# A change to a kernel

A Trainium2 kernel in Tile. Each change is traced through the code before it is run; then its result is given, and at the end why.

## The inputs

From the reference program:

~~~python
kernel_name = 'mk_xattn_seq_d4_seqx_r4_b829f0'
~~~

The reference program's inputs, by name, type and shape:

~~~text
x: float32 [8, 100, 512]
ctx_2048: float32 [8, 361, 512]
mask_Bx1xSxS2_ff0: float32 [8, 1, 100, 361]
L0_xattn_Wq: float32 [512, 512]
L0_xattn_bq: float32 [512]
L0_xattn_Wk: float32 [512, 128]
L0_xattn_bk: float32 [128]
L0_xattn_Wv: float32 [512, 128]
L0_xattn_bv: float32 [128]
L0_xattn_Wo: float32 [512, 512]
L0_xattn_bo: float32 [512]
L0_xattn_gamma: float32 [512]
L0_xattn_beta: float32 [512]
L1_xattn_ln1_w: float32 [512]
L1_xattn_ln1_b: float32 [512]
L1_xattn_ln2_w: float32 [512]
L1_xattn_ln2_b: float32 [512]
L1_xattn_maa_x: float32 [512]
L1_xattn_maa_w: float32 [512]
L1_xattn_maa_k: float32 [512]
L1_xattn_maa_v: float32 [512]
L1_xattn_maa_r: float32 [512]
L1_xattn_maa_g: float32 [512]
L1_xattn_maa_w1: float32 [512, 160]
L1_xattn_maa_w2: float32 [5, 32, 512]
L1_xattn_time_decay: float32 [512]
L1_xattn_decay_w1: float32 [512, 64]
L1_xattn_decay_w2: float32 [64, 512]
L1_xattn_faaaa: float32 [32, 16, 1]
L1_xattn_Wr: float32 [512, 512]
L1_xattn_Wk: float32 [512, 512]
L1_xattn_Wv: float32 [512, 512]
L1_xattn_Wg: float32 [512, 512]
L1_xattn_Wo: float32 [512, 512]
L1_xattn_gn_w: float32 [512]
L1_xattn_gn_b: float32 [512]
L1_xattn_fmaa_k: float32 [512]
L1_xattn_fmaa_r: float32 [512]
L1_xattn_fWk: float32 [512, 512]
L1_xattn_fWr: float32 [512, 512]
L1_xattn_fWv: float32 [512, 512]
L2_xattn_w_q: float32 [512, 512]
L2_xattn_w_k: float32 [512, 512]
L2_xattn_w_v: float32 [512, 512]
L2_xattn_w_o: float32 [512, 512]
L2_xattn_alpha: float32 []
L3_xattn_ln1_scale: float32 [512]
L3_xattn_ln1_offset: float32 [512]
L3_xattn_wq1: float32 [512, 2048]
L3_xattn_bq1: float32 [2048]
L3_xattn_wk1: float32 [512, 2048]
L3_xattn_bk1: float32 [2048]
L3_xattn_wv1: float32 [512, 2048]
L3_xattn_bv1: float32 [2048]
L3_xattn_wo1: float32 [2048, 512]
L3_xattn_bo1: float32 [512]
L3_xattn_bias_k1: float32 [1, 1, 16, 128]
L3_xattn_bias_v1: float32 [1, 1, 16, 128]
L3_xattn_ln2_scale: float32 [512]
L3_xattn_ln2_offset: float32 [512]
L3_xattn_wq2: float32 [512, 2048]
L3_xattn_bq2: float32 [2048]
L3_xattn_wk2: float32 [512, 2048]
L3_xattn_bk2: float32 [2048]
L3_xattn_wv2: float32 [512, 2048]
L3_xattn_bv2: float32 [2048]
L3_xattn_wo2: float32 [2048, 512]
L3_xattn_bo2: float32 [512]
L3_xattn_bias_k2: float32 [1, 1, 16, 128]
L3_xattn_bias_v2: float32 [1, 1, 16, 128]
L3_xattn_ln_mlp_scale: float32 [512]
L3_xattn_ln_mlp_offset: float32 [512]
L3_xattn_w_fc1: float32 [512, 2048]
L3_xattn_b_fc1: float32 [2048]
L3_xattn_w_fc2: float32 [2048, 512]
L3_xattn_b_fc2: float32 [512]
~~~

## The kernel

This version passes the check below. Parts that the changes do not touch are left out, as marked.

~~~python
from contextlib import ExitStack
import numpy as np
import concourse.bass as bass
import concourse.tile as tile
from concourse import mybir
from concourse._compat import with_exitstack
from concourse.masks import make_identity
F32 = mybir.dt.float32
AF = mybir.ActivationFunctionType
ALU = mybir.AluOpType
AX = mybir.AxisListType
PSUM = bass.MemoryType.PSUM
P = 128
B, L, C, S = 8, 100, 512, 361
T = B * L
NC = C // P
HB = B // 2
HT = HB * L
BLK = ((0, 128), (128, 128), (256, S - 256))
KB = 121
FLT_MAX = 3.4028234663852886e38
PV = [
# ... lines 23 to 33 left out
PV_AT, PV_N = {}, 0
# ... lines 35 to 37 left out
RV = [
# ... lines 39 to 41 left out
RV_AT, RV_N = {}, 0
# ... lines 43 to 46 left out
def kernel_body(ctx: ExitStack, tc: tile.TileContext, d: dict, out: bass.AP):
    nc = tc.nc
    const = ctx.enter_context(tc.tile_pool(name="const", bufs=1))
    xpool = ctx.enter_context(tc.tile_pool(name="xres", bufs=1))
    ident = const.tile([P, P], F32, tag="ident", name="ident")
    make_identity(nc, ident)
    pv = const.tile([P, PV_N], F32, tag="pv", name="pv")
    nc.sync.dma_start(out=pv, in_=d["pvec"])
    eps6 = const.tile([P, 1], F32, tag="eps6", name="eps6")
    nc.vector.memset(eps6, 1e-6)
    eps5 = const.tile([P, 1], F32, tag="eps5", name="eps5")
    nc.vector.memset(eps5, 1e-5)
    alpha = const.tile([P, 1], F32, tag="alpha", name="alpha")
    mv = const.tile([L, B, 2], F32, tag="mv", name="mv")
    rstd = const.tile([L, B], F32, tag="rstd", name="rstd")
    def col(name, c):
        at = PV_AT[name] + c
        return pv[:, at : at + 1]
    def row_bcast(dst, name, parts, lo=0, n=None):
        at, size = RV_AT[name]
        n = size if n is None else n
        nc.sync.dma_start(out=dst, in_=d["rvec"][0:1, at + lo : at + lo + n].to_broadcast([parts, n]))
    row_bcast(alpha, "L2_xattn_alpha", P)
    x = [xpool.tile([L, C], F32, tag=f"x{b}", name=f"x{b}") for b in range(B)]
    def load(pool, name, k, n, tag, lo=None):
        t = pool.tile([P, k, n], F32, tag=tag, name=tag)
        src = d[name] if lo is None else d[name][:, lo : lo + n]
        nc.sync.dma_start(out=t, in_=src.rearrange("(c p) n -> p c n", p=P))
        return t
    def mm_sum(dst, pairs):
        for i, (lt, r) in enumerate(pairs):
            nc.tensor.matmul(dst, lhsT=lt, rhs=r, start=(i == 0), stop=(i == len(pairs) - 1))
    def stats(pool, b, into=None):
        st = pool.tile([L, 6], F32, tag="bnst", name="bnst")
        nc.vector.bn_stats(st, x[b])
        nc.vector.bn_aggr((mv if into is None else into)[:, b, :], st)
    def finish_stats(eps):
        nc.scalar.activation(rstd, mv[:, :, 1], AF.Sqrt, bias=eps[:L], scale=1.0)
        nc.vector.reciprocal(rstd, rstd)
    def normalized(dst, b):
        nc.vector.tensor_scalar(
            dst, x[b], mv[:, b, 0:1], rstd[:, b : b + 1], ALU.subtract, ALU.mult
        )
    def to_channels(dst, rows, psum, tag, scale=None, offset=None):
        for h in range(2):
            tiles = [rows(b) for b in range(h * HB, (h + 1) * HB)]
            for c in range(NC):
                pt = psum.tile([P, 512], F32, tag=tag, name="pt")
                for i, t in enumerate(tiles):
                    nc.tensor.transpose(pt[:, i * L : (i + 1) * L], t[:, c * P : (c + 1) * P], ident[:L, :L])
                o = dst[:, c, h * HT : (h + 1) * HT]
                if scale is None:
                    nc.scalar.copy(o, pt[:, :HT])
                else:
                    nc.scalar.activation(o, pt[:, :HT], AF.Identity, scale=col(scale, c), bias=col(offset, c))
    def layer_norm_half(dst, h, pool, psum, tag, scale, offset, bufs=2):
# ... lines 103 to 108 left out
        for i, b in enumerate(bs):
            t = pool.tile([L, C], F32, tag="xhat", name="xhat", bufs=bufs)
            normalized(t, b)
            pt = psum.tile([P, 512], F32, tag=tag, name="pt")
# ... lines 113 to 119 left out
    def layer_norm_channels(dst, pool, psum, tag, scale, offset):
        for b in range(B):
            stats(pool, b)
        finish_stats(eps5)
        def rows(b):
            t = pool.tile([L, C], F32, tag="xhat", name="xhat", bufs=4)
            normalized(t, b)
            return t
        to_channels(dst, rows, psum, tag, scale, offset)
    def transpose_probs(psum, pool, pr, n2):
        pt = psum.tile([P, 512], F32, tag="tp", name="pt")
        for k, n in enumerate((128, 128, n2)):
            nc.tensor.transpose(pt[:n, k * L : (k + 1) * L], pr[:, k * 128 : k * 128 + n], ident[:L, :L])
        at = pool.tile([P, 3, L], F32, tag="probT", name="probT")
        nc.vector.tensor_copy(at[:, 0:2, :].rearrange("p k l -> p (k l)"), pt[:, : 2 * L])
        nc.scalar.copy(at[:n2, 2, :], pt[:n2, 2 * L : 3 * L])
        return at
    NH = 16
    prep = ctx.enter_context(tc.tile_pool(name="prep", bufs=1))
    def prepare(layer, tmp):
        wx = prep.tile([P, NC, NH], F32, tag=f"wx{layer}", name="wx")
        for h in range(NH):
            wq = tmp.tile([P, NC, P], F32, tag="wqx", name="wqx")
            nc.sync.dma_start(out=wq, in_=d[f"L3_xattn_wq{layer}"][h])
            kb = tmp.tile([P, 2, P], F32, tag="kb", name="kb")
# ... lines 145 to 151 left out
        hv = tmp.tile([NH, 3, P], F32, tag="hv", name="hv")
# ... lines 153 to 155 left out
        ch = prep.tile([NH, 1], F32, tag=f"ch{layer}", name="ch")
        nc.vector.tensor_reduce(ch, hv[:, 0], AX.X, ALU.add)
        dv = prep.tile([P, NH], F32, tag=f"dv{layer}", name="dv")
        at, bt = PV_AT[f"L3_xattn_bias_v{layer}"], PV_AT[f"L3_xattn_bv{layer}"]
# ... lines 160 to 163 left out
    folded = ctx.enter_context(tc.tile_pool(name="folded", bufs=1, space=bass.MemoryType.DRAM))
    carry = wctx.enter_context(tc.tile_pool(name="carry", bufs=1))
    mv1 = const.tile([L, B, 2], F32, tag="mv1", name="mv1")
    rstd1 = const.tile([L, B], F32, tag="rstd1", name="rstd1")
    groups = ((0, 1, 2, 3), (4, 5, 6), (7,))
    wpool = wctx.enter_context(tc.tile_pool(name="w", bufs=4))
    with ExitStack() as es:
        p1 = es.enter_context(tc.tile_pool(name="l0_1", bufs=1))
        p2 = es.enter_context(tc.tile_pool(name="l0_2", bufs=2))
        p4 = es.enter_context(tc.tile_pool(name="l0_4", bufs=4))
        ps = es.enter_context(tc.tile_pool(name="l0_ps", bufs=2, space=PSUM))
        NPAIR, PROWS, QR = 4, 800, 115
        row_tiles = [(r, min(QR, PROWS - r)) for r in range(0, PROWS, QR)]
        HV = 17
        keys3 = (0, KB, S - KB)
        wk = load(p1, "L0_xattn_Wk", NC, P, "wk")
        qmask = p1.tile([P, 2], F32, tag="qmask", name="qmask")
        nc.sync.dma_start(out=qmask, in_=d["qmask"])
        kT = p1.tile([P, B, S], F32, tag="kT", name="kT")
        v = p1.tile([KB, B, 3, 8 * HV + 16], F32, tag="v", name="v")
        nc.gpsimd.memset(v, 1.0)
        qb = p1.tile([P, 4, 2], F32, tag="qb", name="qb")
# ... lines 186 to 190 left out
        def evict0(o, i):
            turn0[0] += 1
            if turn0[0] % 2:
                nc.scalar.copy(o, i)
            else:
                nc.vector.tensor_copy(o, i)
        def keys_values(b):
            cx = p2.tile([P, NC, S], F32, tag="cx", name="cx")
# ... lines 199 to 202 left out
            if b == 0:
                wq = load(wpool, "L0_xattn_Wq", NC, C, "w")
                xT = carry.tile([P, NC, T], F32, tag="xa", name="xT")
                nc.sync.dma_start(out=xT, in_=d["xT"].rearrange("(c p) t -> p c t", p=P))
                wv = load(p1, "L0_xattn_Wv", NC, P, "wv")
                bv = p1.tile([P, P], F32, tag="bv", name="bv")
                row_bcast(bv, "L0_xattn_bv", P)
            if b == 1:
# ... lines 211 to 213 left out
                bo = p1.tile([L, C], F32, tag="bo", name="bo")
                row_bcast(bo, "L0_xattn_bo", L)
                gamma = p1.tile([L, C], F32, tag="gamma", name="gamma")
                row_bcast(gamma, "L0_xattn_gamma", L)
                beta = p1.tile([L, C], F32, tag="beta", name="beta")
                row_bcast(beta, "L0_xattn_beta", L)
            pk = ps.tile([P, 512], F32, tag="av", name="pk")
# ... lines 221 to 223 left out
            pw = ps.tile([P, 512], F32, tag="av", name="pw")
# ... lines 225 to 234 left out
        def queries(b, qz):
            for g in range(4):
                if g == 2:
                    yield
                pq = ps.tile([P, 512], F32, tag="av", name="pq")
# ... lines 240 to 250 left out
        def masks(b):
            tiles = []
            for r0, n in row_tiles:
                mk = p2.tile([QR, S], F32, tag="mask", name="mask", bufs=6)
# ... lines 255 to 263 left out
        def scores(b, t, qz):
            r0, n = row_tiles[t]
            banks = []
            for p in range(NPAIR):
                ch = slice(32 * p, 32 * p + 32)
                sc = ps.tile([P, 512], F32, tag="sc", name="sc", bufs=4)
# ... lines 270 to 276 left out
        def softmaxed(t, sc, mk):
            n = row_tiles[t][1]
            pr = p4.tile([QR, S], F32, tag="pr", name="pr", bufs=6)
            nm = p4.tile([QR, 1], F32, tag="nm", name="nm", bufs=6)
            nc.vector.tensor_tensor_reduce(
                out=pr[:n], in0=sc[:n, :S], in1=mk[t][:n], scale=-1.0, scalar=FLT_MAX,
                op0=ALU.add, op1=ALU.min, accum_out=nm[:n],
            )
            nc.scalar.activation(pr[:n], pr[:n], AF.Exp, bias=nm[:n], scale=-1.0)
            return pr
        def turned(t, p, pr, at):
            r0, n = row_tiles[t]
            pt = ps.tile([P, 512], F32, tag="tp", name="pt")
            for k, lo in enumerate(keys3):
                nc.tensor.transpose(pt[:KB, k * n : (k + 1) * n], pr[:n, lo : lo + KB], ident[:n, :n])
            turn0[0] = p
            evict0(at[:, :, r0 : r0 + n], pt[:KB, : 3 * n].rearrange("p (k r) -> p k r", r=n))
        def finish(bs):
            cols = slice(bs[0], bs[-1] + 1)
            nc.scalar.activation(rstd[:, cols], mv[:, cols, 1], AF.Sqrt, bias=eps6[:L], scale=1.0)
            nc.vector.reciprocal(rstd[:, cols], rstd[:, cols])
            for b in bs:
                yield
                nc.vector.scalar_tensor_tensor(x[b], x[b], mv[:, b, 0:1], gamma, ALU.subtract, ALU.mult)
                nc.vector.scalar_tensor_tensor(x[b], x[b], rstd[:, b : b + 1], beta, ALU.mult, ALU.add)
                stats(p2, b, mv1)
            nc.scalar.activation(rstd1[:, cols], mv1[:, cols, 1], AF.Sqrt, bias=eps5[:L], scale=1.0)
            nc.vector.reciprocal(rstd1[:, cols], rstd1[:, cols])
        def values(b, par, ats, y):
            av = ps.tile([P, 512], F32, tag="av", name="av")
# ... lines 307 to 313 left out
            ac = p2.tile([P, HT], F32, tag="ac", name="ac", bufs=1)
            evict0(ac, av[:, :HT])
            yield
            pt = ps.tile([P, 512], F32, tag="av", name="pty")
# ... lines 318 to 320 left out
            rs = p2.tile([L, 4, NPAIR], F32, tag="rs", name="rs")
# ... lines 322 to 329 left out
            pt = ps.tile([P, 512], F32, tag="av", name="pty")
            for c in range(NC):
                nc.tensor.transpose(pt[:, c * L : (c + 1) * L], y[:, c * P : (c + 1) * P], ident[:L, :L])
            yT = p2.tile([P, NC, L], F32, tag="yT", name="yT", bufs=1)
            nc.scalar.copy(yT.rearrange("p c l -> p (c l)"), pt[:, :HT])
            yield
            po = ps.tile([P, 512], F32, tag="av", name="po")
# ... lines 337 to 344 left out
        def fold(left, right, dst):
            a, b_ = load(wpool, left, NC, C, "w"), load(wpool, right, NC, C, "w")
            for c in range(NC):
                pt = ps.tile([P, 512], F32, tag="av", name="pf")
                mm_sum(pt, [(a[:, i, c * P : (c + 1) * P], b_[:, i, :]) for i in range(NC)])
                t = p2.tile([P, C], F32, tag="fo", name="fo", bufs=1)
                nc.scalar.copy(t, pt)
                nc.sync.dma_start(out=dst[:, c, :], in_=t)
                yield
        wqk_d = folded.tile([P, NC, C], F32, tag="wqk", name="wqk_d")
        wvo_d = folded.tile([P, NC, C], F32, tag="wvo", name="wvo_d")
        folding = iter(())
        def advance():
            for g in list(steps):
                try:
                    next(g)
                except StopIteration:
                    steps.remove(g)
        def start(gen):
            steps.append(gen)
        def whole(gen):
            for _ in gen:
                pass
        def new_queries(b):
            qzs[b] = p2.tile([P, 2, 2, 4, L], F32, tag="qz", name="qz")
            return queries(b, qzs[b])
        ordered = {mybir.EngineType.PE, mybir.EngineType.DVE, mybir.EngineType.Activation}
        with tc.manual_schedule(engines=ordered):
# ... lines 373 to 375 left out
            for b in range(B):
                mk = masks(b)
                ats = [p2.tile([KB, 3, PROWS], F32, tag="at", name="at", bufs=6) for _ in range(NPAIR)]
                y = p2.tile([L, C], F32, tag="y", name="y", bufs=1)
# ... lines 380 to 408 left out
    UB, UT = 2, 2 * L
    with ExitStack() as es:
        p1 = es.enter_context(tc.tile_pool(name="l1_1", bufs=1))
        pb = es.enter_context(tc.tile_pool(name="l1_2", bufs=2))
        ps = es.enter_context(tc.tile_pool(name="l1_ps", bufs=3, space=PSUM))
        def const_tile(name, shape, src=None):
            t = p1.tile(shape, F32, tag=name, name=name)
            nc.sync.dma_start(out=t, in_=d[name] if src is None else src)
            return t
        wts = {j: load(wpool, f"L1_xattn_W{j}", NC, C, "w") for j in "kv"}
# ... lines 419 to 421 left out
        w2b = const_tile("w2b", [32, C], d["L1_xattn_maa_w2"][128:160])
        dw1 = load(p1, "L1_xattn_decay_w1", NC, 64, "dw1")
        dw2 = const_tile("dw2", [64, C], d["L1_xattn_decay_w2"])
# ... lines 425 to 431 left out
        wfk = load(p1, "L1_xattn_fWk", NC, C, "wfk")
        wfr = load(p1, "L1_xattn_fWr", NC, C, "wfr")
        wfv = load(p1, "L1_xattn_fWv", NC, C, "wfv")
        xa = carry.tile([P, NC, T], F32, tag="xa", name="xa")
        def bank(name="pm"):
            return ps.tile([P, 512], F32, tag="m", name=name)
        def four(name="four"):
            return ps.tile([P, 4, 512], F32, tag="sp", name=name, bufs=1)
        def two(t):
            return t[:, : 2 * UT].rearrange("p (c t) -> p c t", c=2)
        def wide(name, bufs=5):
            return pb.tile([P, NC, UT], F32, tag="mix", name=name, bufs=bufs)
        def split(t):
            return t.rearrange("p c (b l) -> p c b l", l=L)
        def normed(u, means, rs, scale, offset):
            us = slice(u * UT, (u + 1) * UT)
            pair = [bank("pn") for _ in range(2)]
            for i in range(UB):
                b = u * UB + i
                t = carry.tile([L, C], F32, tag="xhat", name="xhat", bufs=2)
                nc.vector.tensor_scalar(t, x[b], means[:, b, 0:1], rs[:, b : b + 1], ALU.subtract, ALU.mult)
                for c in range(NC):
                    at = (c % 2) * UT + i * L
                    nc.tensor.transpose(pair[c // 2][:, at : at + L], t[:, c * P : (c + 1) * P], ident[:L, :L])
            for c in range(NC):
                nc.scalar.activation(
                    xa[:, c, us], two(pair[c // 2])[:, c % 2], AF.Identity, scale=col(scale, c), bias=col(offset, c)
                )
            return xa[:, :, us]
        def shifted(u, xu, which):
            sx = pb.tile([P, NC, UT], F32, tag="sx", name="sx")
            s4, d4 = split(xu), split(sx)
            nc.gpsimd.tensor_tensor(d4[:, :, :, 1:L], s4[:, :, :, 0 : L - 1], s4[:, :, :, 1:L], ALU.subtract)
            nc.gpsimd.tensor_tensor(
                d4[:, :, :, 0], first[:, which, :, u * UB : (u + 1) * UB], s4[:, :, :, 0], ALU.subtract
            )
            return sx
        def mixed_by(sx, xu, name):
            m = wide("mix")
            for c in range(NC):
                nc.vector.scalar_tensor_tensor(m[:, c], sx[:, c], col(name, c), xu[:, c], ALU.mult, ALU.add)
            return m
        def through(w, m, evict_to):
            for h in range(2):
                pp = bank("pp")
                for i in range(2):
                    c = 2 * h + i
                    mm_sum(two(pp)[:, i], [(w[:, k, c * P : (c + 1) * P], m[:, k]) for k in range(NC)])
                evict_to(slice(2 * h, 2 * h + 2), two(pp))
        def prescan(u):
            xu = normed(u, mv1, rstd1, "L1_xattn_ln1_w", "L1_xattn_ln1_b")
            sx = shifted(u, xu, 1)
            m = mixed_by(sx, xu, "L1_xattn_maa_x")
            pt = bank("pt")
            for lo, n in ((0, 128), (128, 32)):
                at = lo // 128 * UT
                mm_sum(pt[:n, at : at + UT], [(w1[:, c, lo : lo + n], m[:, c]) for c in range(NC)])
            ta = pb.tile([P, UT], F32, tag="ta", name="ta")
            tb = pb.tile([32, UT], F32, tag="tb", name="tb")
            nc.scalar.activation(ta, pt[:, :UT], AF.Tanh)
            nc.scalar.activation(tb, pt[:32, UT : 2 * UT], AF.Tanh)
            mixes = {j: wide("mix") for j in "wkvr"}
            for h in range(2):
# ... lines 495 to 509 left out
            for which in "wkvr":
                nc.gpsimd.tensor_tensor(mixes[which], mixes[which], xu, ALU.add)
            wT = pb.tile([P, NC, UB, L], F32, tag="wT", name="wT")
            nc.gpsimd.memset(wT[:, :, :, 0:1], 0.0)
            pd = bank("pd")
            mm_sum(pd[:64, :UT], [(dw1[:, c], mixes["w"][:, c]) for c in range(NC)])
            dt = pb.tile([64, UT], F32, tag="dt", name="dt", bufs=1)
            nc.scalar.activation(dt, pd[:64, :UT], AF.Tanh)
            e = wide("e")
            for h in range(2):
                pw = bank("pw")
                for i in range(2):
                    c = 2 * h + i
                    nc.tensor.matmul(
                        two(pw)[:, i], lhsT=dw2[:, c * P : (c + 1) * P], rhs=dt, start=True, stop=True
                    )
                for i in range(2):
                    c = 2 * h + i
                    nc.scalar.activation(
                        e[:, c], two(pw)[:, i], AF.Exp, bias=col("L1_xattn_time_decay", c), scale=1.0
                    )
            nc.scalar.activation(wT[:, :, :, 1:L], split(e)[:, :, :, 0 : L - 1], AF.Exp, scale=-1.0)
            out = {"w": wT}
            for which in "vkr":
                t = pb.tile([P, NC, UT], F32, tag=which, name=which)
                through(wts[which], mixes[which], lambda cs, pp: nc.scalar.copy(t[:, cs], pp))
                out[which] = t
            mg = wide("mix")
            for h in range(2):
                pm = bank("pmg")
                for i in range(2):
                    c = 2 * h + i
                    nc.tensor.matmul(
                        two(pm)[:, i], lhsT=w2b[:, c * P : (c + 1) * P], rhs=tb, start=True, stop=True
                    )
                for i in range(2):
                    c = 2 * h + i
                    nc.vector.scalar_tensor_tensor(
                        mg[:, c], two(pm)[:, i], col("L1_xattn_maa_g", c), sx[:, c], ALU.add, ALU.mult
                    )
            nc.gpsimd.tensor_tensor(mg, mg, xu, ALU.add)
            g = pb.tile([P, NC, UT], F32, tag="g", name="g", bufs=1)
            through(wts["g"], mg, lambda cs, pp: nc.scalar.activation(g[:, cs], pp, AF.Silu))
            out["g"] = g
            return out
        def scan(u, r, k, v, w, g):
            y = pb.tile([P, NC, UT], F32, tag="y", name="y", bufs=1)
            pvar = None
            for c in range(NC):
                i2 = c % 2
                kb = k[:, c].rearrange("p (b l) -> p b l", l=L)
                wd = pb.tile([P, 4, UT], F32, tag="wd", name="wd", bufs=1)
# ... lines 562 to 564 left out
                if i2 == 0:
                    py = ps.tile([P, 512], F32, tag="py", name="py", bufs=1)
                for i in range(4):
# ... lines 568 to 573 left out
                    a = pb.tile([P, 4, UB, L], F32, tag="a", name="a")
# ... lines 575 to 581 left out
                    st = pb.tile([P, 4, UT], F32, tag="st", name="st")
# ... lines 583 to 592 left out
                if i2 == 0:
                    pu = bank("pu")
                ruk = pb.tile([P, UT], F32, tag="ruk", name="ruk")
# ... lines 596 to 599 left out
                if i2 == 0:
                    continue
                cs = slice(c - 1, c + 1)
                nc.vector.tensor_tensor(y[:, cs], two(pu), v[:, cs], ALU.mult)
                nc.vector.tensor_tensor(y[:, cs], two(py), y[:, cs], ALU.add)
                pg = bank("pg")
                for i in range(2):
                    nc.tensor.matmul(two(pg)[:, i], lhsT=heads[:, 1], rhs=y[:, c - 1 + i], start=True, stop=True)
                nc.vector.tensor_tensor(y[:, cs], y[:, cs], two(pg), ALU.subtract)
                sq = pb.tile([P, 2, UT], F32, tag="sq", name="sq", bufs=1)
                nc.scalar.activation(sq, y[:, cs], AF.Square)
                if c == 1:
                    pvar = bank("pvar")
                for i in range(2):
                    at = 32 * (c - 1 + i)
                    nc.tensor.matmul(pvar[at : at + 32, :UT], lhsT=pick8, rhs=sq[:, i], start=True, stop=True)
            sd = pb.tile([P, UT], F32, tag="sd", name="sd", bufs=1)
            nc.scalar.activation(sd, pvar[:, :UT], AF.Sqrt, bias=eps5, scale=1.0)
            nc.vector.reciprocal(sd, sd)
            rs = four("rs")
            for c in range(NC):
# ... lines 621 to 629 left out
            return y
        def after(u, y):
            bs = range(u * UB, (u + 1) * UB)
            for i, b in enumerate(bs):
                po = bank("po")
                mm_sum(po[:L, :], [(y[:, c, i * L : (i + 1) * L], wo1[:, c, :]) for c in range(NC)])
                nc.vector.tensor_tensor(x[b], po[:L, :], x[b], ALU.add)
                stats(pb, b)
            cols = slice(u * UB, (u + 1) * UB)
            nc.scalar.activation(rstd[:, cols], mv[:, cols, 1], AF.Sqrt, bias=eps5[:L], scale=1.0)
            nc.vector.reciprocal(rstd[:, cols], rstd[:, cols])
            xu = normed(u, mv, rstd, "L1_xattn_ln2_w", "L1_xattn_ln2_b")
            sx = shifted(u, xu, 0)
            xk = mixed_by(sx, xu, "L1_xattn_fmaa_k")
            xr = mixed_by(sx, xu, "L1_xattn_fmaa_r")
            kk = wide("kk")
            through(wfk, xk, lambda cs, pp: nc.scalar.activation(kk[:, cs], pp, AF.Relu))
            nc.gpsimd.tensor_tensor(kk, kk, kk, ALU.mult)
            for i, b in enumerate(bs):
                ts_ = slice(i * L, (i + 1) * L)
                pr = bank("pr")
                mm_sum(pr[:L, :], [(xr[:, c, ts_], wfr[:, c, :]) for c in range(NC)])
                rr = pb.tile([L, C], F32, tag="rr", name="rr", bufs=1)
                nc.scalar.activation(rr, pr[:L, :], AF.Sigmoid)
                pf = bank("pf")
                mm_sum(pf[:L, :], [(kk[:, c, ts_], wfv[:, c, :]) for c in range(NC)])
                nc.vector.tensor_tensor(rr, pf[:L, :], rr, ALU.mult)
                nc.gpsimd.tensor_tensor(x[b], x[b], rr, ALU.add)
        for u in range(B // UB):
            after(u, scan(u, **prescan(u)))
    with ExitStack() as es:
        p1 = es.enter_context(tc.tile_pool(name="l2_1", bufs=1))
        p2 = es.enter_context(tc.tile_pool(name="l2_2", bufs=2))
        p4 = es.enter_context(tc.tile_pool(name="l2_4", bufs=4))
        ps = es.enter_context(tc.tile_pool(name="l2_ps", bufs=2, space=PSUM))
        wqk = wpool.tile([P, NC, C], F32, tag="w", name="w")
        nc.sync.dma_start(out=wqk, in_=wqk_d)
        wvo = wpool.tile([P, NC, C], F32, tag="w", name="w")
        nc.sync.dma_start(out=wvo, in_=wvo_d)
        xT = p1.tile([P, NC, T], F32, tag="xT", name="xT")
        qk = p1.tile([P, NC, T], F32, tag="qk", name="qk")
        zT = p1.tile([P, NC, T], F32, tag="zT", name="zT")
        to_channels(xT, lambda b: x[b], ps, "tp")
        def through(dst, src, w, scale, hh=(0, 1)):
            for h in hh:
                hs = slice(h * HT, (h + 1) * HT)
                for c in range(NC):
                    pp = ps.tile([P, 512], F32, tag="mm", name="pp")
                    mm_sum(pp[:, :HT], [(w[:, i, c * P : (c + 1) * P], src[:, i, hs]) for i in range(NC)])
                    nc.scalar.activation(dst[:, c, hs], pp[:, :HT], AF.Copy, scale=scale)
        added[1] = prepare(1, p1)
        through(qk, xT, wqk, 1.0 / float(np.sqrt(np.float32(C))))
        def scores(b):
            cx = p2.tile([P, NC, S], F32, tag="cx", name="cx")
            nc.sync.dma_start(
                out=cx, in_=d["ctxT"][:, b * S : (b + 1) * S].rearrange("(c p) s -> p c s", p=P)
            )
            cr = p2.tile([P, 3, C], F32, tag="cr", name="cr", bufs=3)
            nc.sync.dma_start(out=cr[:, 0:2, :], in_=d["ctx_2048"][b, 0:256].rearrange("(k p) n -> p k n", p=P))
            nc.sync.dma_start(out=cr[: S - 256, 2, :], in_=d["ctx_2048"][b, 256:S])
            sc = ps.tile([P, 512], F32, tag="sc", name="sc")
            mm_sum(sc[:L, :S], [(qk[:, c, b * L : (b + 1) * L], cx[:, c, :]) for c in range(NC)])
            return softmax(sc, S, p4) + (cr,)
        def softmax(sc, n, pool):
            nm = pool.tile([L, 1], F32, tag="nm", name="nm")
            nc.vector.tensor_reduce(nm, sc[:L, :n], AX.X, ALU.max, negate=True)
            pr = pool.tile([L, n], F32, tag="pr", name="pr")
            ss = pool.tile([L, 1], F32, tag="ss", name="ss")
            nc.scalar.activation(pr, sc[:L, :n], AF.Exp, bias=nm, scale=1.0, accum_out=ss)
            nc.vector.reciprocal(ss, ss)
            nc.vector.tensor_scalar(pr, pr, ss, None, ALU.mult)
            return (pr,)
        def mixed(b, pr, cr):
            at = transpose_probs(ps, p4, pr, BLK[2][1])
            pz = ps.tile([P, 512], F32, tag="mm", name="pz")
            for c in range(NC):
                mm_sum(
                    pz[:, c * L : (c + 1) * L],
                    [(cr[:n, k, c * P : (c + 1) * P], at[:n, k, :]) for k, (_, n) in enumerate(BLK)],
                )
            nc.scalar.copy(
                zT[:, :, b * L : (b + 1) * L], pz[:, :HT].rearrange("p (c l) -> p c l", l=L)
            )
        def outputs(h):
            for b in range(h * HB, (h + 1) * HB):
                po = ps.tile([P, 512], F32, tag="mm", name="po")
                mm_sum(po[:L, :], [(zT[:, c, b * L : (b + 1) * L], wvo[:, c, :]) for c in range(NC)])
                nc.vector.scalar_tensor_tensor(x[b], po[:L, :], alpha[:L], x[b], ALU.mult, ALU.add)
        before = None
# ... lines 719 to 728 left out
    ROWS = NH * L
    TR = 124
    tiles_of_rows = [(r, min(TR, ROWS - r)) for r in range(0, ROWS, TR)]
    NT = len(tiles_of_rows)
    blocks = (range(0, 3), range(3, 6), range(6, 9), range(9, 13))
    qscale = 1.0 / float(np.sqrt(np.float32(P)))
    with ExitStack() as es:
        big = es.enter_context(tc.tile_pool(name="l3_big", bufs=1))
        p2 = es.enter_context(tc.tile_pool(name="l3_2", bufs=2))
        p4 = es.enter_context(tc.tile_pool(name="l3_4", bufs=3))
        one = es.enter_context(tc.tile_pool(name="l3_1", bufs=1))
        pw = es.enter_context(tc.tile_pool(name="l3_w", bufs=4))
        ps = es.enter_context(tc.tile_pool(name="l3_ps", bufs=2, space=PSUM))
        dram = es.enter_context(tc.tile_pool(name="l3_dram", bufs=2, space=bass.MemoryType.DRAM))
        qz = big.tile([P, HB, NC, ROWS], F32, tag="qz", name="qz")
        probs = [big.tile([P, 3 * KB], F32, tag=f"pr{i}", name=f"pr{i}") for i in range(3)]
# ... lines 745 to 747 left out
        def evict(o, i):
            turn[0] += 1
            if turn[0] % 2:
                nc.scalar.copy(o, i)
            else:
                nc.vector.tensor_copy(o, i)
        def head_tile(name, layer, h, tag, shape):
            t = pw.tile(shape, F32, tag=tag, name=tag)
            nc.sync.dma_start(out=t, in_=d[f"L3_xattn_{name}{layer}"][h])
            return t
        def added_scores(hT, wx, ch):
            pe = ps.tile([P, 512], F32, tag="sc", name="pe")
            mm_sum(pe[:NH, :HT], [(wx[:, c, :], hT[:, c, :]) for c in range(NC)])
            eT = p2.tile([NH, HT], F32, tag="q", name="eT", bufs=3)
            nc.vector.tensor_scalar(eT, pe[:NH, :HT], ch, qscale, ALU.add, ALU.mult)
            ed = dram.tile([HB, ROWS], F32, tag="ed", name="ed")
# ... lines 764 to 766 left out
            er = p2.tile([NT * HB, TR], F32, tag="er", name="er", bufs=1)
# ... lines 768 to 772 left out
            pt = ps.tile([P, 512], F32, tag="sc", name="pt")
            nc.tensor.transpose(pt[:TR, : NT * HB], er, ident[: NT * HB, : NT * HB])
            ep = p2.tile([TR, NT * HB], F32, tag="ep", name="ep", bufs=1)
            nc.vector.tensor_copy(ep, pt[:TR, : NT * HB])
            return ep
        def project_queries(layer, hT, added):
            ep, ahead = None, None
            def through_keys(h, q, wk):
                for c in range(NC):
                    pk = ps.tile([P, 512], F32, tag=("mm", "sc")[c % 2], name="pk", bufs=2)
                    nc.tensor.matmul(pk[:, :HT], lhsT=wk[:, c * P : (c + 1) * P], rhs=q, start=True, stop=True)
                    evict(qz[:, :, c, h * L : (h + 1) * L], pk[:, :HT].rearrange("p (b l) -> p b l", l=L))
            for h in range(NH):
                wq = head_tile("wq", layer, h, "wa", [P, NC, P])
                wk = head_tile("wk", layer, h, "wb", [P, C])
                pq = ps.tile([P, 512], F32, tag="z", name="pq", bufs=2)
                mm_sum(pq[:, :HT], [(wq[:, c, :], hT[:, c, :]) for c in range(NC)])
                q = p2.tile([P, HT], F32, tag="q", name="q", bufs=3)
# ... lines 791 to 800 left out
        def attend(b, i, ep, pd):
            cT = p2.tile([P, NC, S], F32, tag="cT", name="cT")
            nc.sync.dma_start(out=cT, in_=d["ctxTb"][b])
            cr = p2.tile([KB, 3, C], F32, tag="cr", name="cr")
            nc.sync.dma_start(out=cr, in_=d["ctxR"][b])
            for block in blocks:
                r0 = tiles_of_rows[block[0]][0]
                n = sum(tiles_of_rows[t][1] for t in block)
                at = p2.tile([KB, 3, 484], F32, tag="at", name="at")
                for t in block:
                    lo, r = tiles_of_rows[t]
                    sc = ps.tile([P, 512], F32, tag="sc", name="sc")
# ... lines 813 to 815 left out
                    nm = p4.tile([P, 1], F32, tag="nm", name="nm")
                    nc.vector.tensor_reduce(nm[:r], sc[:r, : S + 1], AX.X, ALU.max, negate=True)
                    pr = probs[(i * NT + t) % 3]
                    ss = p4.tile([P, 1], F32, tag="ss", name="ss")
# ... lines 820 to 824 left out
                    pt = ps.tile([P, 512], F32, tag="tp", name="pt")
# ... lines 826 to 833 left out
                for c in range(NC):
                    pz = ps.tile([P, 512], F32, tag="z", name="pz")
# ... lines 836 to 843 left out
        def project_outputs(layer, half, pd, dv):
            oT = big.tile([P, NC, HT], F32, tag="oT", name="oT")
            heads, wos = [], []
            for h in range(NH):
                wv = head_tile("wv", layer, h, "wa", [P, NC, P])
                wos.append(head_tile("wo", layer, h, "wb", [P, C]))
                u = p2.tile([P, HB, L], F32, tag="u", name="u")
# ... lines 851 to 856 left out
                pa = ps.tile([P, 512], F32, tag="mm", name="pa", bufs=2)
                mm_sum(pa[:, :HT], [(wv[:, c, :], qz[:, :, c, h * L : (h + 1) * L]) for c in range(NC)])
                aT = p2.tile([P, HT], F32, tag="aT", name="aT", bufs=3)
                nc.vector.tensor_tensor(aT, pa[:, :HT], u.rearrange("p b l -> p (b l)"), ALU.add)
                heads.append(aT)
                if h % 2 == 1:
                    for c in range(NC):
                        po = ps.tile([P, 512], F32, tag="mm", name="po", bufs=2)
# ... lines 865 to 874 left out
            for i in range(HB):
                b = half * HB + i
                pt = ps.tile([P, 512], F32, tag="tp", name="pt")
# ... lines 878 to 880 left out
        def normalize(layer, half):
            hT = one.tile([P, NC, HT], F32, tag="hT", name="hT")
            layer_norm_half(hT, half, p2, ps, "tp", f"L3_xattn_ln{layer}_scale", f"L3_xattn_ln{layer}_offset")
            return hT
        steps = [(layer, half) for layer in (1, 2) for half in range(2)]
        hT = normalize(*steps[0])
        for n, (layer, half) in enumerate(steps):
# ... lines 888 to 891 left out
            pd = dram.tile([HB, ROWS], F32, tag="pd", name="pd")
# ... lines 893 to 897 left out
    FF = 2048
    with ExitStack() as es:
        p1 = es.enter_context(tc.tile_pool(name="mlp_1", bufs=1))
        p2 = es.enter_context(tc.tile_pool(name="mlp_2", bufs=2))
        p4 = es.enter_context(tc.tile_pool(name="mlp_4", bufs=4))
        ps = es.enter_context(tc.tile_pool(name="mlp_ps", bufs=4, space=PSUM))
        w1 = [load(p1, "L3_xattn_w_fc1", NC, C, f"fc1_{i}", lo=i * C) for i in range(FF // C)]
        w2 = p1.tile([P, FF // P, C], F32, tag="fc2", name="fc2")
        nc.sync.dma_start(out=w2, in_=d["L3_xattn_w_fc2"].rearrange("(c p) n -> p c n", p=P))
        b2 = p1.tile([L, C], F32, tag="b2", name="b2")
        row_bcast(b2, "L3_xattn_b_fc2", L)
        hT = p1.tile([P, NC, T], F32, tag="hT", name="hT")
# ... lines 910 to 912 left out
        for h in range(2):
            hs = slice(h * HT, (h + 1) * HT)
            gT = p2.tile([P, FF // P, HT], F32, tag="gT", name="gT")
            for f in range(FF // P):
                i, lo = f // NC, (f % NC) * P
                pp = ps.tile([P, 512], F32, tag="a", name="pp")
                mm_sum(pp[:, :HT], [(w1[i][:, c, lo : lo + P], hT[:, c, hs]) for c in range(NC)])
                nc.scalar.activation(gT[:, f, :], pp[:, :HT], AF.Gelu, bias=col("L3_xattn_b_fc1", f), scale=1.0)
            for b in range(h * HB, (h + 1) * HB):
                lo = (b - h * HB) * L
                po = ps.tile([P, 512], F32, tag="b", name="po")
# ... lines 924 to 936 left out
    def by_group(w):
        return w.reshape(-1, 8, 4, 16).transpose(0, 2, 1, 3).reshape(-1, C)
# ... lines 939 to 947 left out
        rows = [a[f"L3_xattn_{n}{i}"].reshape(16, P) for n in ("bias_k", "bk", "bq")]
# ... lines 949 to 955 left out
    def by_key(w):
        return w.reshape(-1, NC, 8, 16).transpose(0, 1, 3, 2).reshape(-1, C)
# ... lines 958 to 987 left out
def kernel(**inputs):
# ... lines 989 to 992 left out
    for name, arr in _layouts(inputs).items():
        arrays[f"in_{name}"] = arr
        aps[name] = nc.dram_tensor(f"in_{name}", arr.shape, mybir.dt.from_np(arr.dtype), kind="ExternalInput").ap()
    out = nc.dram_tensor("out_0", (B, L, C), F32, kind="ExternalOutput").ap()
# ... lines 997 to 1001 left out
~~~

## The check

Each version is built for the chip and then run in the instruction-level simulator with its race detector on. The run must end, and the outputs must be finite and agree with the reference within bounds. A version can fail by a data race, a semaphore race, a deadlock, NaN or inf, wrong values, a read of memory that it has not written, or a refusal by the build. The simulator fills memory that was never written with NaN and refuses most reads of bytes that still belong to an earlier tile. Tile gives a tile its slot at its first write; tiles of one tag take their slots in the order in which the code first writes them, while other ready work may be reordered; a deadlock over slots is found when the kernel is built. The race detector takes semaphore waits and drains, with what follows from them, as order. Queue order serves between TensorE's matmuls and transposes, except in the row-tile case below; on another engine it does not order a compute instruction's write after an earlier compute instruction's read, whatever the distance. It also counts as data races, when nothing orders them, two engines on one PSUM bank and 32-partition quadrant, reads included; two matmuls from different row tiles of one tiling mode into one bank and quadrant; and two Pool instructions in which different Q7 cores both read or both write the same 16 partitions, the cores being counted from each operand's start partition. A wait on an engine's compute instruction covers its earlier compute instructions. Most reads of SBUF or PSUM bytes last written under another tensor's name are refused, padding included.

## Change 1, to the kernel above

~~~diff
--- before.py
+++ after.py
@@ -407,6 +407,7 @@
             while steps:
                 advance()
     UB, UT = 2, 2 * L
+    L1_ORDERED = {mybir.EngineType.PE}
     with ExitStack() as es:
         p1 = es.enter_context(tc.tile_pool(name="l1_1", bufs=1))
         pb = es.enter_context(tc.tile_pool(name="l1_2", bufs=2))
@@ -432,9 +433,8 @@
         wfk = load(p1, "L1_xattn_fWk", NC, C, "wfk")
         wfr = load(p1, "L1_xattn_fWr", NC, C, "wfr")
         wfv = load(p1, "L1_xattn_fWv", NC, C, "wfv")
-        xa = carry.tile([P, NC, T], F32, tag="xa", name="xa")
-        def bank(name="pm"):
-            return ps.tile([P, 512], F32, tag="m", name=name)
+        def bank(name="pm", tag="m", bufs=2):
+            return ps.tile([P, 512], F32, tag=tag, name=name, bufs=bufs)
         def four(name="four"):
             return ps.tile([P, 4, 512], F32, tag="sp", name=name, bufs=1)
         def two(t):
@@ -443,8 +443,9 @@
             return pb.tile([P, NC, UT], F32, tag="mix", name=name, bufs=bufs)
         def split(t):
             return t.rearrange("p c (b l) -> p c b l", l=L)
-        def normed(u, means, rs, scale, offset):
-            us = slice(u * UT, (u + 1) * UT)
+        def normed(u, means, rs, scale, offset, out):
+            xu = pb.tile([P, NC, UT], F32, tag="xu", name="xu", bufs=3)
+            out.append(xu)
             pair = [bank("pn") for _ in range(2)]
             for i in range(UB):
                 b = u * UB + i
@@ -455,9 +456,9 @@
                     nc.tensor.transpose(pair[c // 2][:, at : at + L], t[:, c * P : (c + 1) * P], ident[:L, :L])
             for c in range(NC):
                 nc.scalar.activation(
-                    xa[:, c, us], two(pair[c // 2])[:, c % 2], AF.Identity, scale=col(scale, c), bias=col(offset, c)
-                )
-            return xa[:, :, us]
+                    xu[:, c], two(pair[c // 2])[:, c % 2], AF.Identity, scale=col(scale, c), bias=col(offset, c)
+                )
+            yield
         def shifted(u, xu, which):
             sx = pb.tile([P, NC, UT], F32, tag="sx", name="sx")
             s4, d4 = split(xu), split(sx)
@@ -478,18 +479,24 @@
                     c = 2 * h + i
                     mm_sum(two(pp)[:, i], [(w[:, k, c * P : (c + 1) * P], m[:, k]) for k in range(NC)])
                 evict_to(slice(2 * h, 2 * h + 2), two(pp))
-        def prescan(u):
-            xu = normed(u, mv1, rstd1, "L1_xattn_ln1_w", "L1_xattn_ln1_b")
+                yield
+        def prescan(u, out):
+            got = []
+            yield from normed(u, mv1, rstd1, "L1_xattn_ln1_w", "L1_xattn_ln1_b", got)
+            xu = got[0]
             sx = shifted(u, xu, 1)
+            yield
             m = mixed_by(sx, xu, "L1_xattn_maa_x")
+            yield
             pt = bank("pt")
             for lo, n in ((0, 128), (128, 32)):
                 at = lo // 128 * UT
                 mm_sum(pt[:n, at : at + UT], [(w1[:, c, lo : lo + n], m[:, c]) for c in range(NC)])
-            ta = pb.tile([P, UT], F32, tag="ta", name="ta")
-            tb = pb.tile([32, UT], F32, tag="tb", name="tb")
+            ta = pb.tile([P, UT], F32, tag="ta", name="ta", bufs=1)
+            tb = pb.tile([32, UT], F32, tag="tb", name="tb", bufs=1)
             nc.scalar.activation(ta, pt[:, :UT], AF.Tanh)
             nc.scalar.activation(tb, pt[:32, UT : 2 * UT], AF.Tanh)
+            yield
             mixes = {j: wide("mix") for j in "wkvr"}
             for h in range(2):
                 pm = four("pm")
@@ -507,14 +514,36 @@
                             mixes[which][:, c], pm[:, j, i * UT : (i + 1) * UT],
                             col(f"L1_xattn_maa_{which}", c), sx[:, c], ALU.add, ALU.mult,
                         )
+                yield
             for which in "wkvr":
                 nc.gpsimd.tensor_tensor(mixes[which], mixes[which], xu, ALU.add)
+            mg = wide("mix")
+            for h in range(2):
+                pm = bank("pmg")
+                for i in range(2):
+                    c = 2 * h + i
+                    nc.tensor.matmul(
+                        two(pm)[:, i], lhsT=w2b[:, c * P : (c + 1) * P], rhs=tb, start=True, stop=True
+                    )
+                for i in range(2):
+                    c = 2 * h + i
+                    nc.vector.scalar_tensor_tensor(
+                        mg[:, c], two(pm)[:, i], col("L1_xattn_maa_g", c), sx[:, c], ALU.add, ALU.mult
+                    )
+            yield
             wT = pb.tile([P, NC, UB, L], F32, tag="wT", name="wT")
             nc.gpsimd.memset(wT[:, :, :, 0:1], 0.0)
+            nc.gpsimd.tensor_tensor(mg, mg, xu, ALU.add)
             pd = bank("pd")
             mm_sum(pd[:64, :UT], [(dw1[:, c], mixes["w"][:, c]) for c in range(NC)])
             dt = pb.tile([64, UT], F32, tag="dt", name="dt", bufs=1)
             nc.scalar.activation(dt, pd[:64, :UT], AF.Tanh)
+            yield
+            out.update(w=wT)
+            for which in "vkr":
+                t = pb.tile([P, NC, UT], F32, tag=which, name=which)
+                yield from through(wts[which], mixes[which], lambda cs, pp: nc.scalar.copy(t[:, cs], pp))
+                out[which] = t
             e = wide("e")
             for h in range(2):
                 pw = bank("pw")
@@ -528,32 +557,14 @@
                     nc.scalar.activation(
                         e[:, c], two(pw)[:, i], AF.Exp, bias=col("L1_xattn_time_decay", c), scale=1.0
                     )
+                yield
             nc.scalar.activation(wT[:, :, :, 1:L], split(e)[:, :, :, 0 : L - 1], AF.Exp, scale=-1.0)
-            out = {"w": wT}
-            for which in "vkr":
-                t = pb.tile([P, NC, UT], F32, tag=which, name=which)
-                through(wts[which], mixes[which], lambda cs, pp: nc.scalar.copy(t[:, cs], pp))
-                out[which] = t
-            mg = wide("mix")
-            for h in range(2):
-                pm = bank("pmg")
-                for i in range(2):
-                    c = 2 * h + i
-                    nc.tensor.matmul(
-                        two(pm)[:, i], lhsT=w2b[:, c * P : (c + 1) * P], rhs=tb, start=True, stop=True
-                    )
-                for i in range(2):
-                    c = 2 * h + i
-                    nc.vector.scalar_tensor_tensor(
-                        mg[:, c], two(pm)[:, i], col("L1_xattn_maa_g", c), sx[:, c], ALU.add, ALU.mult
-                    )
-            nc.gpsimd.tensor_tensor(mg, mg, xu, ALU.add)
-            g = pb.tile([P, NC, UT], F32, tag="g", name="g", bufs=1)
-            through(wts["g"], mg, lambda cs, pp: nc.scalar.activation(g[:, cs], pp, AF.Silu))
+            g = pb.tile([P, NC, UT], F32, tag="g", name="g", bufs=2)
             out["g"] = g
-            return out
-        def scan(u, r, k, v, w, g):
-            y = pb.tile([P, NC, UT], F32, tag="y", name="y", bufs=1)
+            yield from through(wts["g"], mg, lambda cs, pp: nc.scalar.activation(g[:, cs], pp, AF.Silu))
+        def scan(u, out, r, k, v, w, g):
+            y = pb.tile([P, NC, UT], F32, tag="y", name="y", bufs=2)
+            out.update(y=y, g=g)
             pvar = None
             for c in range(NC):
                 i2 = c % 2
@@ -590,32 +601,39 @@
                             two(py)[32 * q : 32 * q + 32, i2], lhsT=gather[:, i], rhs=st[:, q],
                             start=(i == 0), stop=(i == 3),
                         )
+                    if i < 3:
+                        yield
                 if i2 == 0:
-                    pu = bank("pu")
+                    pu = bank("pu", "n", 1)
                 ruk = pb.tile([P, UT], F32, tag="ruk", name="ruk")
                 nc.vector.scalar_tensor_tensor(
                     ruk, r[:, c], col("L1_xattn_faaaa", c), k[:, c], ALU.mult, ALU.mult
                 )
                 nc.tensor.matmul(two(pu)[:, i2], lhsT=heads[:, 0], rhs=ruk, start=True, stop=True)
                 if i2 == 0:
+                    yield
                     continue
                 cs = slice(c - 1, c + 1)
                 nc.vector.tensor_tensor(y[:, cs], two(pu), v[:, cs], ALU.mult)
                 nc.vector.tensor_tensor(y[:, cs], two(py), y[:, cs], ALU.add)
-                pg = bank("pg")
+                pg = bank("pg", "n", 1)
                 for i in range(2):
                     nc.tensor.matmul(two(pg)[:, i], lhsT=heads[:, 1], rhs=y[:, c - 1 + i], start=True, stop=True)
                 nc.vector.tensor_tensor(y[:, cs], y[:, cs], two(pg), ALU.subtract)
                 sq = pb.tile([P, 2, UT], F32, tag="sq", name="sq", bufs=1)
                 nc.scalar.activation(sq, y[:, cs], AF.Square)
                 if c == 1:
-                    pvar = bank("pvar")
+                    pvar = bank("pvar", "n", 1)
                 for i in range(2):
                     at = 32 * (c - 1 + i)
                     nc.tensor.matmul(pvar[at : at + 32, :UT], lhsT=pick8, rhs=sq[:, i], start=True, stop=True)
+                if c == 1:
+                    yield
             sd = pb.tile([P, UT], F32, tag="sd", name="sd", bufs=1)
             nc.scalar.activation(sd, pvar[:, :UT], AF.Sqrt, bias=eps5, scale=1.0)
             nc.vector.reciprocal(sd, sd)
+            out.update(sd=sd)
+        def after(u, y, g, sd):
             rs = four("rs")
             for c in range(NC):
                 qs = slice(32 * c, 32 * c + 32)
@@ -627,23 +645,28 @@
                 nc.vector.scalar_tensor_tensor(
                     y[:, c], y[:, c], col("L1_xattn_gn_b", c), g[:, c], ALU.add, ALU.mult
                 )
-            return y
-        def after(u, y):
+            yield
             bs = range(u * UB, (u + 1) * UB)
             for i, b in enumerate(bs):
                 po = bank("po")
                 mm_sum(po[:L, :], [(y[:, c, i * L : (i + 1) * L], wo1[:, c, :]) for c in range(NC)])
                 nc.vector.tensor_tensor(x[b], po[:L, :], x[b], ALU.add)
                 stats(pb, b)
+                yield
             cols = slice(u * UB, (u + 1) * UB)
             nc.scalar.activation(rstd[:, cols], mv[:, cols, 1], AF.Sqrt, bias=eps5[:L], scale=1.0)
             nc.vector.reciprocal(rstd[:, cols], rstd[:, cols])
-            xu = normed(u, mv, rstd, "L1_xattn_ln2_w", "L1_xattn_ln2_b")
+            yield
+            got = []
+            yield from normed(u, mv, rstd, "L1_xattn_ln2_w", "L1_xattn_ln2_b", got)
+            xu = got[0]
             sx = shifted(u, xu, 0)
+            yield
             xk = mixed_by(sx, xu, "L1_xattn_fmaa_k")
             xr = mixed_by(sx, xu, "L1_xattn_fmaa_r")
+            yield
             kk = wide("kk")
-            through(wfk, xk, lambda cs, pp: nc.scalar.activation(kk[:, cs], pp, AF.Relu))
+            yield from through(wfk, xk, lambda cs, pp: nc.scalar.activation(kk[:, cs], pp, AF.Relu))
             nc.gpsimd.tensor_tensor(kk, kk, kk, ALU.mult)
             for i, b in enumerate(bs):
                 ts_ = slice(i * L, (i + 1) * L)
@@ -651,12 +674,41 @@
                 mm_sum(pr[:L, :], [(xr[:, c, ts_], wfr[:, c, :]) for c in range(NC)])
                 rr = pb.tile([L, C], F32, tag="rr", name="rr", bufs=1)
                 nc.scalar.activation(rr, pr[:L, :], AF.Sigmoid)
+                yield
                 pf = bank("pf")
                 mm_sum(pf[:L, :], [(kk[:, c, ts_], wfv[:, c, :]) for c in range(NC)])
                 nc.vector.tensor_tensor(rr, pf[:L, :], rr, ALU.mult)
                 nc.gpsimd.tensor_tensor(x[b], x[b], rr, ALU.add)
-        for u in range(B // UB):
-            after(u, scan(u, **prescan(u)))
+                if i == 0:
+                    yield
+        NU, STEPS = B // UB, 16
+        ready, done = [{} for _ in range(NU)], [{} for _ in range(NU)]
+        with tc.manual_schedule(engines=L1_ORDERED):
+            for _ in prescan(0, ready[0]):
+                pass
+            for u in range(NU + 1):
+                others = []
+                if u + 1 < NU:
+                    others.append((prescan(u + 1, ready[u + 1]), 21))
+                if u > 0:
+                    others.append((after(u - 1, **done[u - 1]), 15))
+                if u == NU:
+                    for gen, _ in others:
+                        for _ in gen:
+                            pass
+                    break
+                s, counts = 0, [0] * len(others)
+                for _ in scan(u, done[u], **ready[u]):
+                    s += 1
+                    for j, (gen, n) in enumerate(others):
+                        while counts[j] * STEPS < s * n:
+                            counts[j] += 1
+                            next(gen, None)
+                for j, (gen, n) in enumerate(others):
+                    k = counts[j]
+                    for _ in gen:
+                        k += 1
+                    assert k <= n + 2, (k, n)
     with ExitStack() as es:
         p1 = es.enter_context(tc.tile_pool(name="l2_1", bufs=1))
         p2 = es.enter_context(tc.tile_pool(name="l2_2", bufs=2))
~~~

### Trace

Step 1. The diff in order.
- `L1_ORDERED`: a set holding only PE.
- `xa` of layer 1 is removed. `bank` takes tag and bufs, "m" now with 2 slots.
- `normed`: becomes a generator and writes a new tile `xu` (`[P, NC, UT]`, tag "xu", 3 slots), passed back in a list.
- `through`: yields after each half.
- `prescan`: yields added. `ta` and `tb` go to 1 slot, `mg` (tag "mix") moves before `wT`, the v/k/r projections move before `e`, and `g` gets 2 slots.
- `scan`: `y` gets 2 slots and yields are added. `pu`, `pg` and `pvar` move to tag "n" with 1 slot.
- `after`: takes over `rs = four("rs")` with the scaling by `sd`, and gets yields.
- Driver: `scan(u)` drives `prescan(u+1)` and `after(u-1)` under `manual_schedule`.

Step 2. PSUM space. Each `bank` tile is `[P, 512]` fp32, or 2048 B, one bank. The tags take m 2, n 1, py 1 and sp 4 (`[P, 4, 512]`), which is 8 banks. The Trainium skill's page on PSUM gives 8 banks per partition, so it fits exactly. Before the change it was 3 + 1 + 4 = 8.

Step 3. SBUF space. `xu` adds 3 x 3200 = 9600 B, and `g` and `y` add 3200 each. `ta` and `tb` give back 800 each. Net growth is 14400 B per partition. The slot of tag "xa" in `carry` stays, because layer 0's `xT` uses it. The total cannot be formed, since many tiles are in left-out lines, so a refusal for space remains an open minor risk.

Step 4. Yield counts. `prescan`: normed 1, shifted 2, m 3, ta/tb 4, the four halves 5 and 6, mg 7, dt 8, v 9-10, k 11-12, r 13-14, e 15-16, g 17-18. `after`: 1 for rs, 2-3 for po, 4, normed 5, sx 6, xk/xr 7, wfk 8-9, then 10, 11, 12. `scan`: 4 + 4 + 4 + 3 = 15. The assertion `k <= n + 2` compares at most about 19 with 23 and 13 with 17. An extra `next(gen, None)` on a spent generator is harmless, though a count can include it: at s = 15 the counts are 20 and 15, still in bounds.

Step 5. Does the "mix" tag (5 slots) run out? At s = 7, prescan has passed segment 10 (v is spent), leaving k, r and mg, and after's segment 7 adds xk and xr, so 5 are live. At s = 8, prescan's segment 11 reads half 0 of k, and after's segment 8 first writes `kk`, a sixth. Its Relu is on ScalarE, which is not in `L1_ORDERED`. TensorE can go on: the kk product holds one "m" bank, and segment 12's product takes the other once segment 11's copy to `t` is done. Those matmuls are k's last readers, so k's slot comes free and `kk` gets it. No cycle shows here.

Step 6. Do tiles passed between generators stay valid? `out.update(w=wT)`, v, k, r and g are set before `scan(u+1, **ready[u+1])`, because both others are drained at the end of each u. `done[u]` has y, g and sd before `after(u, **done[u])`. The lambda's `t` is rebound only after its `yield from through` ends. `sd` has 1 slot: `after(u-1)` reads it in its first segment, at s = 1, and `scan(u)` writes it only at the end.

Step 7. Tag "n", 1 slot, run through `scan(0)`.
- c = 0: `pu = bank("pu", "n", 1)`. The matmul with `heads[:, 0]` writes `two(pu)[:, 0]`, taking the slot.
- c = 1: the second half of `pu` is written, and `nc.vector.tensor_tensor(y[:, cs], two(pu), v[:, cs], ALU.mult)` is its last reader. The slot is free for `pg`.
- `pg` is written twice and read by the subtract. The slot is free for `pvar`.
- `if c == 1: pvar = bank("pvar", "n", 1)`. Matmuls write partitions 0:32 and 32:64, so `pvar` has the slot.

Step 8. When does `pvar` let go? Its remaining accesses are the matmuls at c = 3, with `at = 32 * (c - 1 + i)` = 64 and 96, and `nc.scalar.activation(sd, pvar[:, :UT], AF.Sqrt, ...)` after the loop. A tile's release depends on all its accessors, so the slot is held until that Sqrt.

Step 9. c = 2: `i2 == 0`, so `pu = bank("pu", "n", 1)` makes a new tile of tag "n". Its first write is `nc.tensor.matmul(two(pu)[:, i2], lhsT=heads[:, 0], rhs=ruk, ...)`. It needs the only slot, held by `pvar`.

Step 10. Could reordering free it, as it did for `kk`? The Sqrt needs the c = 3 matmuls into `pvar`. They take `rhs=sq[:, i]`, and `sq` is the Square of `y[:, 2:4]`. That `y` is written by the multiply with `two(pu)` of c = 2 and 3. So `pu` waits for `pvar`'s release, which waits for data made from `pu`. The cycle is in data and holds in any order of instructions; the PE order only tightens it. Nor could another slot serve: `bufs=1` is passed explicitly, and all 8 banks are assigned.

Step 11. Was this held off before? There `pvar` sat in tag "m" with 3 slots, leaving two for `pu`, `pg` and the rest. The left-out lines of `scan` cannot close the cycle, since `pvar`, both `pu` writes and the Sqrt are all printed.

Step 12. Remaining places. In `normed`, `pair` takes both "m" slots, and every printed "m" bank has its eviction written before its yield. "sp" is taken by `prescan`'s halves and by `rs`; whether `scan` also takes it lies in left-out lines. `mg` is first written by VectorE in both halves, before the Pool add that reads it.

Step 13. Weighing. The cycle on tag "n" is certain at u = 0, c = 2 on every schedule, and is found when the kernel is built. SBUF overflow is possible but cannot be shown. The forecast is a slot deadlock.

Verdict before the run: it deadlocks (chance of passing: 3 in 100).

### Result

The version deadlocked.

~~~text
DeadlockException: Deadlock detected!
Tile w_6245 (needed by I-6246, InstDMACopy from kernel.py::718) is waiting for a slot of tag 'w' (without tag= or offset=, a tile's tag is its name) of pool 'w' (bufs=4); all of that tag's slots are held by w_3777, w_3779, w_3793, w_3795.
Tile ruk_4640 (needed by I-4641, InstTensorScalarPtr from kernel.py::609) is waiting for a slot of tag 'ruk' (without tag= or offset=, a tile's tag is its name) of pool 'l1_2' (bufs=2); all of that tag's slots are held by ruk_4396, ruk_4488.
Tile a_4463 (needed by I-4464, InstTensorCopy from kernel.py::586) is waiting for a slot of tag 'a' (without tag= or offset=, a tile's tag is its name) of pool 'l1_2' (bufs=2); all of that tag's slots are held by a_4411, a_4448.
Tile wT_5352 (needed by I-5353, InstMemset from kernel.py::535) is waiting for a slot of tag 'wT' (without tag= or offset=, a tile's tag is its name) of pool 'l1_2' (bufs=2); all of that tag's slots are held by wT_4209, wT_4749.
Tile pu_4395 (needed by I-4398, InstMatmult from kernel.py::612) is waiting for a slot of tag 'n' of pool 'l1_ps' (bufs=1); all of that tag's slots are held by pvar_4281.
If the tiles on a line above must be live at the same time, raise bufs= for their tag or give some of them another tag.
  line 1049, in kernel: with tile.TileContext(nc) as tc:
~~~

## Trying a fix

Steps 8 to 10 found it: `pu_4395`, written by `I-4698`'s counterpart in the message, `I-4398`, waits for tag 'n' (bufs=1), held by `pvar_4281`. The repair here ends each `pvar` inside its own pair of chunks; a slot of "m" would starve `normed`, and no ninth bank exists.

~~~diff
--- before.py
+++ after.py
@@ -566,5 +566,5 @@
             y = pb.tile([P, NC, UT], F32, tag="y", name="y", bufs=2)
             out.update(y=y, g=g)
-            pvar = None
+            sd = pb.tile([P, UT], F32, tag="sd", name="sd", bufs=1)
             for c in range(NC):
                 i2 = c % 2
@@ -623,13 +623,12 @@
                 sq = pb.tile([P, 2, UT], F32, tag="sq", name="sq", bufs=1)
                 nc.scalar.activation(sq, y[:, cs], AF.Square)
-                if c == 1:
-                    pvar = bank("pvar", "n", 1)
+                pvar = bank("pvar", "n", 1)
                 for i in range(2):
                     at = 32 * (c - 1 + i)
                     nc.tensor.matmul(pvar[at : at + 32, :UT], lhsT=pick8, rhs=sq[:, i], start=True, stop=True)
+                hp = slice(32 * (c - 1), 32 * (c + 1))
+                nc.scalar.activation(sd[hp], pvar[hp, :UT], AF.Sqrt, bias=eps5[hp], scale=1.0)
                 if c == 1:
                     yield
-            sd = pb.tile([P, UT], F32, tag="sd", name="sd", bufs=1)
-            nc.scalar.activation(sd, pvar[:, :UT], AF.Sqrt, bias=eps5, scale=1.0)
             nc.vector.reciprocal(sd, sd)
             out.update(sd=sd)
~~~

Each `pvar` is now read by a Sqrt over its own 64 partitions straight after its two matmuls, so "n" passes from `pu` to `pg` to `pvar` and on. The one `sd` slot is taken earlier, at c = 1, but `after(u-1)` has read the old `sd` at s = 1. No memory is added. What remains is the "mix" handover at s = 8 and 9, the left-out uses of "sp", and SBUF space; these are moderate risks. Chance of passing: 77 in 100.

The patched version passed the check.

The pass confirms that the "n" cycle is gone and that no second slot deadlock, on "mix" or "sp", lay behind it; the patched version was not run on a chip. The patch cures the fault and gives up only the single Sqrt. Two slips in the cause: the message prints no `I-4698`, only "needed by I-4398"; and `pvar` in "m" would not meet `normed`, traced at s = 1 and 5, but the k and `kk` handover at s = 8 and 9.

## Why change 1 failed

The rule is Tile's own and shows in the message: a slot is freed only after all accessors of its tile. So a tile that waits for data computed from a later tile of its one-slot tag can never release the slot, in any instruction order. Before the change, `pvar` held one of three slots of tag "m", and two were left for `pu` and `pg`. The message's other tile lines are likely consequences of the stalled PE queue.

On a chip. The build stops while the instructions are being ordered, so no program exists and nothing reaches a chip.

The trace in hindsight. The forecast of the trace was right, and steps 8 to 10 decided it.

One slip, mended within step 4: "at most about 19 with 23 and 13 with 17"; the counts reach 20 and 15 at s = 15, still under 23 and 17.

Step 3 left the SBUF total open. The patched version keeps every tile size and slot count of the failing version and builds, so the space was enough. Step 5's finding that tag "mix" closes no cycle is borne out too, since the patched version leaves that tag's tiles and their order as they were. Step 12 left the use of "sp" in `scan` to left-out lines; the same pass shows no deadlock on it.

To carry over. When PSUM tiles are moved to a tag with one slot, list each tile's first write and last access through the whole loop. A tile that collects results over several trips must not share the slot with a tile that is first written after it and that its later results are computed from.
